# A change to a kernel

A Trainium2 kernel in raw Bass. Each change is traced through the code before it is run; then its result is given, and at the end why.

## The inputs

From the reference program:

~~~python
kernel_name = 'mk_decoder_preln_d2_seqx_r4_0ae1ba'
~~~

The reference program's inputs, by name, type and shape:

~~~text
x: float32 [2, 1024, 256]
ctx_1024: float32 [2, 77, 256]
mask_BxS2_bf0: bool [2, 77]
L0_attn_norm_w: float32 [256]
L0_attn_W_in: float32 [1024, 256]
L0_attn_conv_w: float32 [512, 1, 4]
L0_attn_conv_b: float32 [512]
L0_attn_W_x: float32 [192, 512]
L0_attn_W_dt: float32 [512, 64]
L0_attn_b_dt: float32 [512]
L0_attn_A_log: float32 [512, 64]
L0_attn_Dp: float32 [512]
L0_attn_W_out: float32 [256, 512]
L0_xattn_W_q: float32 [256, 256]
L0_xattn_W_k: float32 [256, 256]
L0_xattn_W_v: float32 [256, 256]
L0_xattn_W_o: float32 [256, 256]
L0_ffn_ln1_w: float32 [256]
L0_ffn_ln1_b: float32 [256]
L0_ffn_ln2_w: float32 [256]
L0_ffn_ln2_b: float32 [256]
L0_ffn_conv_w: float32 [256, 1, 3]
L0_ffn_attn_w: float32 [256, 768]
L0_ffn_proj_w: float32 [256, 256]
L0_ffn_router_w: float32 [256, 4]
L0_ffn_expert_wv: float32 [4, 256, 2048]
L0_ffn_expert_proj: float32 [4, 1024, 256]
L1_attn_w_qkv: float32 [768, 256]
L1_attn_w_proj: float32 [256, 256]
L1_attn_b_proj: float32 [256]
L1_xattn_W: float32 [256, 256]
L1_xattn_b: float32 [256]
L1_ffn_W1: float32 [1024, 256]
L1_ffn_b1: float32 [1024]
L1_ffn_W2: float32 [256, 1024]
L1_ffn_b2: float32 [256]
~~~

## The kernel

This version passes the check below. Parts that the changes do not touch are left out, as marked.

~~~python
import math
from contextlib import ExitStack
import concourse.bass as bass
from concourse import mybir
F32 = mybir.dt.float32
BF16 = mybir.dt.bfloat16
PART = mybir.dt.float32r
I32 = mybir.dt.int32
ALU = mybir.AluOpType
ACT = mybir.ActivationFunctionType
AX = mybir.AxisListType
P = 128
B, T, D = 2, 1024, 256
# ... lines 14 to 17 left out
CPB = T // W
DI, DS, DC, DR = 512, 64, 4, 64
CI = DI // P
PAIR = 2
DB = P // PAIR
G, NB = DS // PAIR, DI // DB
QT = W // P
# ... lines 25 to 27 left out
TAPS = 3
# ... lines 29 to 38 left out
        self.sem, self.base = sem, 0
# ... lines 40 to 53 left out
def spread(ap, k):
    p, n = ap.shape
    return ap.rearrange("p (a n) -> p a n", a=1).broadcast_to([p, k, n])
# ... lines 57 to 68 left out
def norm(k, src, dst, centre=True, eps=EPS, weight=None, bias=None, loads=(), later=(), later_in=None, fills=(),
         tiles=(), beside=(), out=None, arrives=None, then=None):
    nc, ps = k.nc, k.ps
# ... lines 72 to 78 left out
    with ExitStack() as ctx:
# ... lines 80 to 108 left out
        def _(pe):
# ... lines 110 to 156 left out
            for n, t in enumerate(tiles):
# ... lines 158 to 172 left out
                if t.after:
                    pe.wait_ge(went_by.sem, went_by.at(t.after))
# ... lines 175 to 180 left out
        def _(dve):
            def centre_chunk(c):
                dve.wait_ge(mean_ready.sem, mean_ready.at(c + 1))
                dve.tensor_tensor(chunk(dst, c), chunk(src, c), spread(ps[:, c, :], C),
# ... lines 185 to 194 left out
            def scale(c):
                dve.wait_ge(rstd_ready.sem, rstd_ready.at(c + 1))
                dve.tensor_tensor(chunk(dst, c), chunk(body, c), spread(rstd[:, c, :], C),
# ... lines 198 to 282 left out
        def _(pool):
            if arrives:
                arrives.fetch(pool)
            for n, (to, value) in enumerate(fills):
                pool.memset(to, value).then_inc(filled.sem, 1)
                pool.wait_ge(filled.sem, filled.at(n + 1))
            for c in range(BY_POOL):
# ... lines 290 to 292 left out
                pool.tensor_tensor(chunk(dst, c), chunk(body, c), spread(rstd[:, c, :], C),
# ... lines 294 to 308 left out
    filled.passed(len(fills))
# ... lines 310 to 318 left out
def norm_twice(k, src, once, twice, weight, bias, loads):
    nc, ps = k.nc, k.ps
# ... lines 321 to 326 left out
    with ExitStack() as ctx:
# ... lines 328 to 389 left out
        def _(dve):
            def centre(c):
                dve.wait_ge(mean_ready.sem, mean_ready.at(c + 1))
                dve.tensor_tensor(chunk(twice, c), chunk(src, c), spread(ps[:, c, :], C),
# ... lines 394 to 403 left out
            def scale_once(c):
                dve.wait_ge(rstd_ready.sem, rstd_ready.at(c + 1))
                dve.scalar_tensor_tensor(chunk(once, c), chunk(twice, c), -0.5, spread(rstd[:, c, 0, :], C),
                                         ALU.mult, ALU.mult).then_inc(once_ready.sem, 1)
            def scale_twice(c):
                dve.wait_ge(once_ready.sem, once_ready.at(c + 1))
                dve.tensor_tensor(chunk(twice, c), chunk(twice, c), spread(rstd[:, c, 1, :], C),
# ... lines 411 to 420 left out
        def _(pool):
            pool.wait_ge(moved.sem, moved.at(16 * len(loads)))
            pool.tensor_scalar(factor[:], weight, -0.5 / math.sqrt(1 + EPS), None, ALU.mult).then_inc(factor_ready.sem, 1)
            for c in range(BY_POOL):
                pool.wait_ge(once_ready.sem, once_ready.at(c + 1))
                pool.tensor_tensor(chunk(twice, c), chunk(twice, c), spread(rstd[:, c, 1, :], C),
# ... lines 427 to 437 left out
class Gathered:
# ... lines 439 to 443 left out
    def fetch(self, pool):
        per = W // P
        for c in range(NCH):
            pool.dma_start(self.rows[:, c * per:(c + 1) * per, :],
# ... lines 448 to 468 left out
class Projected:
# ... lines 470 to 475 left out
    def turn(self, pe, c):
        for m in range(C):
            prods = self.products(c, m)
            for i, (lhs, rhs) in enumerate(prods):
                mm = pe.matmul(self.k.ps[:, c + NCH * m, :], lhs, rhs, start=(i == 0), stop=(i == len(prods) - 1))
# ... lines 481 to 489 left out
class Tile:
    def __init__(self, products, engine, take, rows=P, cols=W, copies=(), chunk=None, after=0, needs=None,
                 completes=None):
        self.products, self.engine, self.take, self.rows, self.cols = products, engine, take, rows, cols
        self.copies, self.chunk, self.after, self.needs, self.completes = copies, chunk, after, needs, completes
def signals_taken(k):
    return {"act": k.sig("taken_act"), "dve": k.sig("taken_dve")}
def takes_of(tiles):
    done = {"act": 0, "dve": 0}
    count = []
    for t in tiles:
        done[t.engine] += 1
        count.append(done[t.engine])
# ... lines 503 to 507 left out
def take_tiles(eng, name, k, tiles, beside=()):
    summed, taken, went_by = k.sig("summed"), k.sig("taken_" + name), k.sig("went_by")
    own, went = 0, 0
    for n, t in enumerate(tiles):
# ... lines 512 to 514 left out
        if t.after:
            eng.wait_ge(went_by.sem, went_by.at(t.after))
# ... lines 517 to 528 left out
        self.fetch, self.normalise, self.tiles, self.needs = fetch, normalise, tiles, needs
        self.attended, self.pairs, self.fetches, self.by_dma = attended, pairs, fetches, by_dma
def project(k, tiles, banks=8, pending=None, beside=()):
    nc, ps = k.nc, k.ps
    own = len(tiles)
    if pending:
        tiles = tiles + pending.tiles
# ... lines 536 to 540 left out
    for t in tiles:
        done[t.engine] += 1
        count.append(done[t.engine])
# ... lines 544 to 546 left out
    with nc.Block() as block:
        @block.tensor
        def _(pe):
            for n, t in enumerate(tiles):
                if t.after:
                    pe.wait_ge(went_by.sem, went_by.at(t.after))
# ... lines 553 to 597 left out
    followed.passed(sum(len(t.copies) for t in tiles))
# ... lines 599 to 607 left out
def copy_to(dst, func=ACT.Copy, scale=1.0):
    return lambda eng, bank: eng.activation(dst, bank, func, scale=scale)
def dve_copy_to(dst):
# ... lines 611 to 631 left out
def opening(k, a, XN, rms_w, loads):
    nc, ps, X = k.nc, k.ps, k.X
# ... lines 634 to 649 left out
    with ExitStack() as ctx:
# ... lines 651 to 745 left out
        def _(dve):
            def centre(c):
                dve.wait_ge(mean_ready.sem, mean_ready.at(c + 1))
                dve.tensor_tensor(chunk(XN, c), chunk(X, c), spread(ps[:, c, :], C), ALU.subtract)\
# ... lines 750 to 758 left out
            def scale(c):
                dve.wait_ge(rstd_ready.sem, rstd_ready.at(c + 1))
                dve.tensor_tensor(chunk(XN, c), chunk(XN, c), spread(rstd[:, c, :], C), ALU.mult)\
# ... lines 762 to 787 left out
            dve.tensor_copy(k.ident16[:], k.ident[:]).then_inc(cast.sem, 1)
            dve.tensor_copy(k.late_key[:], masks[:, 0, :]).then_inc(cast.sem, 1)
# ... lines 790 to 805 left out
        def _(pool):
            for c in range(BY_POOL):
                pool.wait_ge(rstd_ready.sem, rstd_ready.at(c + 1))
                pool.tensor_tensor(chunk(XN, c), chunk(XN, c), spread(rstd[:, c, :], C), ALU.mult)\
# ... lines 810 to 827 left out
def mamba(k, a, zs, w_out):
    X = k.X
    with ExitStack() as ctx:
        room = [k.sb(n, [P, QT, NB, PAIR, DB], ctx=ctx) for n in ("dbu_even", "dbu_odd")]
        flat = [r[:, :, :, :, :].rearrange("p a b c d -> p (a b c d)") for r in room]
        XN = flat[0].rearrange("p (c n) -> p c n", c=C)
# ... lines 834 to 839 left out
        for b in range(B):
            with ExitStack() as bctx:
                mamba_batch(k, b, a, room, flat, w, zs, w_out, vec, A, diag, bctx)
def scan_weights(a, flat):
    sizes = (C * 2 * DI, CI * (DR + 2 * DS), DI)
    at = [sum(sizes[:n]) for n in range(4)]
# ... lines 846 to 849 left out
def mamba_batch(k, b, a, room, flat, w, zs, w_out, vec, A, diag, ctx):
# ... lines 851 to 857 left out
    with ExitStack() as c2:
        scan_inputs(k, b, flat, xn, w, vec, A, diag, zs, (zs, w_out) if b else None, du_t, b_t, near, room[0], c2)
    reload = []
    if b + 1 < B:
        reload = scan_weights(a, flat[1])[1]
        reload.append((flat[0][:, 0:C * T].rearrange("p (c n) -> p c n", c=C), k.xn_rows))
    with ExitStack() as c2:
        scan(k, b, A, room, du_t, b_t, near, diag, zs, reload, c2)
def out_products(zs, w_out, h, m):
    return [(w_out[:, c, m * P:(m + 1) * P], zs[:, c, h * W:(h + 1) * W]) for c in range(CI)]
def scan_inputs(k, b, flat, xn, w, vec, A, diag, zs, earlier, du_t, b_t, near, first_dbu, ctx):
    nc, ps = k.nc, k.ps
# ... lines 870 to 896 left out
    def by_dve(tile):
# ... lines 898 to 904 left out
    takes_dve = [t for t in order if by_dve(t)]
# ... lines 906 to 925 left out
        cols, n = slice(h * W, (h + 1) * W), h * SOFT
# ... lines 927 to 930 left out
    with nc.Block() as block:
        @block.tensor
        def _(pe):
            if b:
                pe.wait_ge(again.sem, again.at(16 * 4))
            for n, (kind, h, m) in enumerate(order):
                if n >= 8:
                    old = order[n - 8]
                    sem = taken_dve if by_dve(old) else taken
# ... lines 940 to 1170 left out
def scan(k, b, A, room, du_t, b_t, near, diag, zs, reload, ctx):
    nc, ps = k.nc, k.ps
# ... lines 1173 to 1176 left out
    MADE_AT = [sum(1 for n in range(SLICES) if max(0, n - 1) <= b) for b in range(NB)]
# ... lines 1178 to 1191 left out
    def count(signal, q, i, per, n):
        return i * per + signal.at(q * LOOPS * per + n)
# ... lines 1194 to 1201 left out
    def product(q, i, g, n, t):
# ... lines 1203 to 1207 left out
        return (room[(g + 1) % 2][:, t, :, n, :], du_t[:, chunk, :].rearrange("p (b d) -> p b d", d=DB),
                b_t[:, chunk, at(i * (GB * PAIR), (g + 1) * PAIR + n)])
    with nc.Block() as block:
# ... lines 1211 to 1237 left out
        def _(pool):
            def body(q, i):
                for quad in range(QUADS):
# ... lines 1241 to 1249 left out
                    pool.tensor_tensor(x, x, spread(c_bc[:, g, :], 4), ALU.mult).then_inc(weighed.sem, 1)
# ... lines 1251 to 1299 left out
        def _(pe):
            pe.sem_inc(turned.sem, 1)
            pe.sem_inc(summed.sem, RING)
            def skip(q):
# ... lines 1304 to 1306 left out
                for c in range(CI):
                    mm = pe.matmul(ps[:, ACC + c, :], diag[:, c, :], hs[:, U_SLOT, c, :], start=True, stop=False,
                                   skip_group_check=True)
                mm.then_inc(skipped.sem, 1)
            def turn(q, i, s):
# ... lines 1312 to 1315 left out
                for t in range(QT):
                    mm = pe.transpose(ps[:, DBU + s % RING, t * P:(t + 1) * P],
                                      room[g % 2][:, t, blk, :, :].rearrange("p n d -> p (n d)"), k.ident[:])
                mm.then_inc(turned.sem, 1)
            def sums(q, i, quad):
                pe.wait_ge(weighed.sem, count(weighed, q, i, QUADS, quad + 1))
                for j in range(4):
                    lo = j % 2 * DB
                    mm = pe.matmul(ps[lo:lo + DB, ACC + quad % 2 * 2 + j // 2, :], k.sel2[:, :],
                                   hs[:, quad % RING, j, :], start=False, stop=False, skip_group_check=True)
# ... lines 1326 to 1354 left out
class Job:
    def __init__(self, q, kk, v, out):
        self.q, self.kk, self.v, self.out, self.masked = q, kk, v, out, False
def attention(k, jobs, nk, causal, recip, root, lag, wo, ctx, beside=(), by_pe=0):
    nc, ps = k.nc, k.ps
# ... lines 1360 to 1363 left out
    for job in jobs:
        if not job.masked:
# ... lines 1366 to 1388 left out
        cols = slice(qc * W, (qc + 1) * W)
# ... lines 1390 to 1403 left out
    steps_of, ends = [], []
    for job in jobs:
        for qc in range(CPB):
            tiles = range(min(KT, (qc + 1) * W // P) if causal else KT)
            for group in range(GROUPS):
                for t in tiles:
                    steps_of.append((job, qc, group, t, max(0, t * P - qc * W) if causal else 0, t == 0,
                                     t == tiles[-1]))
                ends.append(len(steps_of))
    NS, NG = len(steps_of), len(ends)
    max_in = k.sig("max_in1")
    second = ends[NG // 2 - 1]
    in_time = [(n - lag) // 2 for n in range(NG) if n % 2 == 1 and n >= lag]
    with ExitStack() as c2:
# ... lines 1418 to 1420 left out
        def _(pe):
            def scores(s):
# ... lines 1423 to 1436 left out
                for j in range(4 if diag else 0):
                    m = 2 * s + j // 2
                    mm = pe.matmul(ps[:, 2 * (m % 3) + j % 2, first:first + P], k.ident16[:], k.early_query[:],
                                   start=False, stop=True, skip_group_check=True)
                    mm.then_inc(score.sem, 1)
            def sums(s):
                job, qc, group, t, first, opens, closes = steps_of[s]
                n = ends.index(next(e for e in ends if e > s))
# ... lines 1445 to 1449 left out
                for j in range(4):
                    mm = pe.matmul(ps[32 * j:32 * j + 32, 6 + n % 2, first:W], job.vh[:, group, j, t, :],
                                   prob[:, (2 * s + j // 2) % 4, j % 2, first:W],
                                   start=opens, stop=closes, skip_group_check=True)
# ... lines 1454 to 1484 left out
        def _(dve):
# ... lines 1486 to 1497 left out
            for n in range(NG):
                dve.wait_ge(used.sem, used.at(ends[n]))
# ... lines 1500 to 1552 left out
                wait_fetched(act, pair)
                total = recip[:, pair % SLOTS, :]
            else:
                total = ps[:, 2 * (pair - by_dma) + 1, :]
            act.activation(root[:, n, :], total, ACT.Abs_reciprocal_sqrt).then_inc(inverted.sem, 1)
            act.wait_ge(inverted.sem, inverted.at(2 * n + 1))
            act.activation(root[:, n, :], root[:, n, :], ACT.Square).then_inc(inverted.sem, 1)
    def normalise_late(dve, until=PAIRS, since=0):
        for n, pair in enumerate(late):
            if not since <= pair < until:
                continue
            e, qc, c = places[pair]
            x, total, inverse = jobs[e].q[:, c, qc * W:(qc + 1) * W], recip[:, pair % SLOTS, :], root[:, n, :]
            unscaled, sums_in = x, total
            if pair < by_dma:
                wait_fetched(dve, pair)
            else:
                unscaled, sums_in = [ps[:, 2 * (pair - by_dma) + w, :] for w in range(2)]
            dve.wait_ge(inverted.sem, inverted.at(2 * n + 2))
            dve.tensor_tensor(total, sums_in, inverse, ALU.mult).then_inc(refined.sem, 1)
            dve.wait_ge(refined.sem, refined.at(2 * n + 1))
            dve.scalar_tensor_tensor(inverse, total, 2.0, inverse, ALU.subtract, ALU.mult).then_inc(refined.sem, 1)
            dve.wait_ge(refined.sem, refined.at(2 * n + 2))
            dve.scalar_tensor_tensor(x, unscaled, -1.0, inverse, ALU.mult, ALU.mult).then_inc(attended.sem, 2)
    tiles, needs = [], []
    for e, job in enumerate(jobs):
        for h in range(CPB):
            for m in range(C):
                prods = [(wo[:, c, m * P:(m + 1) * P], job.q[:, c, h * W:(h + 1) * W]) for c in range(C)]
                tiles.append(Tile(prods, "dve", add_bank(job.out[:, m, h * W:(h + 1) * W])))
                needs.append((e * CPB + h + 1) * C)
    fetches = [(fetched_pool[s], len(range(s, by_pool, SLOTS))) for s in range(SLOTS)]
    return Pending(None if by_pe else lambda sp: fetch_sums(sp, fetched, PAIRS - 1), invert_late, normalise_late,
                   len(late), tiles, needs, attended, PAIRS,
                   fetches, by_dma)
class MaxRows:
    def __init__(self, k, jobs, negmax, rows, max_in):
        self.k, self.jobs, self.negmax, self.rows, self.max_in = k, jobs, negmax, rows, max_in
        self.tiles = T // P
        self.part = len(jobs) * self.tiles // 2
        self.banks = self.part // 4
    def turn(self, pe, part, bank):
        for n in range(self.part):
            at = part * self.part + n
            mm = pe.transpose(self.k.ps[0:H, bank + n // 4, n % 4 * P:(n % 4 + 1) * P],
                              self.negmax[:, at // self.tiles, at % self.tiles, :], self.k.ident[:])
        return mm
    def copy(self, dve, part, bank):
        at = slice(part * self.part * P, (part + 1) * self.part * P)
        return dve.tensor_copy(self.rows[:].rearrange("p e t -> p (e t)")[:, at],
                               self.k.ps[0:H, bank:bank + self.banks, :].rearrange("p a b -> p (a b)"))
    def put_rows(self, sp, part):
        e, first = part * self.part // self.tiles, part * self.part % self.tiles * P
        cols = slice(first, first + self.part * P)
        for group in range(H // 4):
            c, par = divmod(group, 2)
            spare = 16 * (1 - par)
            sp.dma_start(self.jobs[e].qx[spare:P:32, par, c, cols], self.rows[4 * group:4 * group + 4, e, cols])\
              .then_inc(self.max_in[part].sem, 16)
def maxima(k, jobs, nk, causal, prob, negmax, later, ctx):
    nc, ps = k.nc, k.ps
    TILES = T // P
    STRIPS = 4
    masked_act, masked_dve, v_spread = k.sig("masked_act"), k.sig("masked_dve"), k.sig("v_spread")
    scored, maxed, turned, joined = k.sig("scored"), k.sig("maxed"), k.sig("turned"), k.sig("max_joined")
    max_in = later.max_in
    WIDE = [t for t in range(TILES) if (t + 1) * P > W] if causal else []
    first_wide = WIDE[0] if WIDE else TILES
    NJ = len(jobs)
    to_mask = [job for job in jobs if not job.masked]
    fills = []
    for e in range(NJ):
        for t in range(TILES):
            n = (t + 1) * P if causal else nk
            for o in range(0, n, W):
                m = min(W, n - o)
                per = 4 if m <= W // 4 else 2 if m <= W // 2 else 1
                for g in range(0, 4, per):
                    fills.append((e, t, o, m, W // per, range(g, g + per), causal and o + m == n))
    PART = NJ * TILES // 2
    early = 2 + max(f for f, (e, t, *_) in enumerate(fills) if e * TILES + t < PART)
    fills.insert(early, None)
    NF = len(fills)
    scores_to = [STRIPS * sum(len(fill[5]) for fill in fills[:f + 1] if fill) for f in range(NF)]
    with ExitStack() as c2:
        far = k.sb("negmax_far", [P, NJ, TILES, H], ctx=c2)
        block = c2.enter_context(nc.Block())
        @block.scalar
        def _(act):
            for job in to_mask:
                act.activation(job.qx[:, 0], job.q, ACT.Copy, scale=k.heads[:, 0:1]).then_inc(masked_act.sem, 1)
                act.activation(job.kx[:, 0], job.kk, ACT.Identity, scale=k.heads[:, 2:3],
                               bias=k.heads[:, 4:5]).then_inc(masked_act.sem, 1)
        @block.gpsimd
        def _(pool):
            if to_mask:
                pool.wait_ge(masked_act.sem, masked_act.at(2 * NJ))
                pool.wait_ge(masked_dve.sem, masked_dve.at(2 * NJ))
            for e, job in enumerate(jobs):
                pool.memset(job.vh[:], 1.0).then_inc(v_spread.sem, 1)
                pool.wait_ge(v_spread.sem, v_spread.at(5 * e + 1))
                for group in range(H // 4):
                    c, par = divmod(group, 2)
                    pool.tensor_copy(job.vh[:, group, :, :, 0:DK],
                                     job.v[:].rearrange("p t (c j r d) -> p c r j t d", c=C, j=4, r=2)[:, c, par])\
                        .then_inc(v_spread.sem, 1)
            if nk < P:
                pool.wait_ge(v_spread.sem, v_spread.at(5 * NJ))
                pool.memset(prob[64:P, :, :, :], 0.0).then_inc(v_spread.sem, 1)
        @block.tensor
        def _(pe):
            for f, fill in enumerate(fills):
                if fill is None:
                    pe.wait_ge(maxed.sem, maxed.at(f - 1))
                    later.turn(pe, 0, STRIPS * (f % 2)).then_inc(turned.sem, 1)
                    continue
                e, t, o, m, room, groups, masked = fill
                qx, kx = jobs[e].qx, jobs[e].kx
                if to_mask and (t, o, groups[0]) == (0, 0, 0):
                    pe.wait_ge(masked_act.sem, masked_act.at(2 * e + 2))
                    pe.wait_ge(masked_dve.sem, masked_dve.at(2 * e + 2))
                if f >= 2:
                    pe.wait_ge(maxed.sem, maxed.at(f - 1))
                for n, group in enumerate(groups):
                    c, par = divmod(group, 2)
                    at = n * room
                    for j in range(STRIPS):
                        strip = slice(32 * j, 32 * j + 32)
                        mm = pe.matmul(ps[:, STRIPS * (f % 2) + j, at:at + m], qx[strip, par, c, t * P:(t + 1) * P],
                                       kx[strip, par, c, o:o + m], start=True, stop=True)
                        if not masked:
                            mm.then_inc(scored.sem, 1)
                    for j in range(STRIPS if masked else 0):
                        pe.matmul(ps[:, STRIPS * (f % 2) + j, at + m - P:at + m], k.ident16[:], k.late_key[:],
                                  start=False, stop=True, skip_group_check=True).then_inc(scored.sem, 1)
        @block.vector
        def _(dve):
            for job in to_mask:
                dve.tensor_scalar(job.qx[:, 1], job.q, k.heads[:, 1:2], None, ALU.mult).then_inc(masked_dve.sem, 1)
                dve.tensor_scalar(job.kx[:, 1], job.kk, k.heads[:, 3:4], k.heads[:, 5:6], ALU.mult, ALU.add)\
                   .then_inc(masked_dve.sem, 1)
            for f, fill in enumerate(fills):
                if fill is None:
                    dve.wait_ge(turned.sem, turned.at(1))
                    later.copy(dve, 0, STRIPS * (f % 2)).then_inc(maxed.sem, 1)
                    continue
                e, t, o, m, room, groups, _ = fill
                per = len(groups)
                banks = ps[:, STRIPS * (f % 2):STRIPS * (f % 2) + STRIPS, 0:per * room]\
                    .rearrange("p j (g n) -> p j g n", g=per)
                to = (far if o else negmax)[:, e, t, :].rearrange("p (g j) -> p j g", j=STRIPS)
                dve.wait_ge(scored.sem, scored.at(scores_to[f]))
                dve.tensor_reduce(to[:, :, groups[0]:groups[0] + per], banks[:, :, :, 0:m], AX.X, ALU.max,
                                  negate=True).then_inc(maxed.sem, 1)
            if WIDE:
                dve.wait_ge(maxed.sem, maxed.at(NF))
                near = negmax[:, :, first_wide:TILES, :]
                dve.tensor_tensor(near, near, far[:, :, first_wide:TILES, :], ALU.min).then_inc(joined.sem, 1)
        @block.sync
        def _(sp):
            sp.wait_ge(maxed.sem, maxed.at(early + 1))
            later.put_rows(sp, 0)
            sp.wait_ge(max_in[0].sem, max_in[0].at(16 * H // 4))
        c2.pop_all().close()
    masked_act.passed(2 * len(to_mask))
    masked_dve.passed(2 * len(to_mask))
    v_spread.passed(NJ * (H // 4 + 1) + (1 if nk < P else 0))
    scored.passed(scores_to[-1])
    maxed.passed(NF)
    joined.passed(1 if WIDE else 0)
    turned.passed(1)
    max_in[0].passed(16 * H // 4)
def add_bank(x):
    return lambda eng, bank: eng.tensor_tensor(x, x, bank, ALU.add)
def cross(k, a, zs, w_out):
    X = k.X
    with ExitStack() as ctx:
        XN = k.sb("XN", [P, C, N], ctx=ctx)
        w = [k.sb(n, [P, C, D], ctx=ctx) for n in ("wq", "wk", "wv", "wo")]
        cx = k.sb("cx", [P, C, B * S2], ctx=ctx)
        recip = k.sb("recip", [P, B * CPB * C, W], ctx=ctx)
        root = k.sb("recip_root", [P, 4, W], ctx=ctx)
        jobs, tiles = [], []
        for b in range(B):
            kk = k.sb("kk", [P, C, S2], ctx=ctx)
            v = k.sb("v", [P, 1, D], ctx=ctx)
            job = Job(k.sb("q", [P, C, T], ctx=ctx)[:], kk[:], v, X[:, :, b * T:(b + 1) * T])
            job.qx = k.sb("qx", [P, 2, C, T], ctx=ctx)
            job.kx = k.sb("kx", [P, 2, C, S2], ctx=ctx)
            job.masked = True
            jobs.append(job)
        def queries(job, m, cols):
            def take(act, bank):
                act.activation(job.qx[:, 0, m, cols], bank, ACT.Copy, scale=k.heads[:, 0:1])
                return act.activation(job.qx[:, 1, m, cols], bank, ACT.Copy, scale=k.heads[:, 1:2])
            return take
        def keys(job, m):
            def take(dve, bank):
                dve.tensor_scalar(job.kx[:, 0, m, :], bank, k.heads[:, 2:3], k.heads[:, 4:5], ALU.mult, ALU.add)
                return dve.tensor_scalar(job.kx[:, 1, m, :], bank, k.heads[:, 3:4], k.heads[:, 5:6], ALU.mult, ALU.add)
            return take
        steps(k, "chain", [("dve", lambda e, job=job: e.memset(job.v[:], 0.0)) for job in jobs])
        for b, job in enumerate(jobs):
            for h in range(CPB):
                for m in range(C):
                    prods = [(w[0][:, c, m * P:(m + 1) * P], XN[:, c, b * T + h * W:b * T + (h + 1) * W])
                             for c in range(C)]
                    tiles.append(Tile(prods, "act", queries(job, m, slice(h * W, (h + 1) * W)), chunk=b * CPB + h))
        for b, job in enumerate(jobs):
            for m in range(C):
                prods = [(w[1][:, c, m * P:(m + 1) * P], cx[:, c, b * S2:(b + 1) * S2]) for c in range(C)]
                tiles.append(Tile(prods, "dve", keys(job, m), cols=S2))
            prods = [(cx[:, c, b * S2:(b + 1) * S2], w[2][:, c, :]) for c in range(C)]
            tiles.append(Tile(prods, "dve", dve_copy_to(job.v[0:S2, 0, :]), rows=S2, cols=D))
        norm(k, X, XN, loads=[(cx[:], a["ctx"])] + [(t[:], a["cross_" + n]) for t, n in zip(w, "qkvo")], tiles=tiles,
             arrives=Projected(k, tuple(range(NCH - CPB, NCH)), lambda c, m: out_products(zs, w_out, c - (NCH - CPB), m)))
        pending = attention(k, jobs, S2, False, recip, root, 9, w[3], ctx, by_pe=2)
        project(k, [], pending=pending)
def decoder(k, a, out):
    X = k.X
    with ExitStack() as ctx:
        H2 = k.sb("H2", [P, C, N], ctx=ctx)
        vec = k.sb("ffn_vec", [P, C, 4 + TAPS], ctx=ctx)
        with ExitStack() as c1:
            HN = k.sb("HN", [P, C, N], ctx=c1)
            w = k.sb("w_attn", [P, C, 3 * D], ctx=c1)
            swap = k.sb("swap", [P, P], ctx=c1)
            wo = k.sb("w_proj", [P, C, D], ctx=c1)
            rope = k.sb("rope", [P, 2, T], ctx=c1)
            norm_twice(k, X, H2, HN, vec[:, :, 0], vec[:, :, 1],
                       [(vec[:], a["ffn_vec"]), (w[:], a["ffn_attn"]), (wo[:], a["ffn_proj"]), (rope[:], a["rope"]),
                        (swap[:], a["swap"]), (k.empty[:, D:D + 1], a["no_token"])])
            qs = [k.sb("q", [P, C, T], ctx=c1) for b in range(B)]
            recip = k.sb("recip", [P, 2, W], ctx=c1)
            root = k.sb("recip_root", [P, 1, W], ctx=c1)
            hc = [k.sb("hc", [P, C, T], ctx=c1) for b in range(B)]
            pending = None
            for b in range(B):
                with ExitStack() as c2:
                    pending = causal_batch(k, b, HN, hc, H2, vec, w, wo, swap, rope, qs[b], recip, root, pending, c2)
            project(k, [], pending=pending)
        room = [k.sb(n, [P, size], ctx=ctx)[:, :]
                for n, size in (("hn_then_ff", C * N), ("rows_then_linear", C * N + N // P))]
        w1, w2 = room[0][:, 0:C * FF], room[0][:, C * FF:C * FF + FF // P * D]
        sizes = (C * 3 * D, C * D, C, P)
        at = [sum(sizes[:n]) for n in range(len(sizes) + 1)]
        w, wo, bias, same = [room[1][:, at[n]:at[n + 1]] for n in range(len(sizes))]
        w, wo = w.rearrange("p (c n) -> p c n", c=C), wo.rearrange("p (c n) -> p c n", c=C)
        experts(k, a, H2, vec, room[0].rearrange("p (c n) -> p c n", c=C), room[1].rearrange("p (t d) -> p t d", d=D + 1),
                [(w, a["lin_qkv"]), (w1, a["ff_w1"]), (w2, a["ff_w2"]), (wo, a["lin_proj"]),
                 (bias, a["lin_bias"]), (same, a["same_head"])])
        t1, t2 = (k.sb(n, [P, size], PART, ctx=ctx)[:, :] for n, size in (("ff_t1", C * FF), ("ff_t2", FF // P * D)))
        linear(k, w, wo, bias, same, w1, w2, t1, t2, H2[:, :, :].rearrange("p c n -> p (c n)")[:, 0:C * FF])
        cross_one(k, a)
        feed_forward(k, a, t1, t2, room[0].rearrange("p (f n) -> p f n", n=W), out)
def taps(HN, hc, vec, b):
    ops = []
    for h in range(CPB):
        lo, hi = h * W, (h + 1) * W
        for c in range(C):
            x, y = HN[:, c, b * T:(b + 1) * T], hc[b][:, c, :]
            ops.append(lambda e, c=c, x=x, y=y, lo=lo, hi=hi: e.tensor_scalar(
                y[:, lo:hi], x[:, lo:hi], vec[:, c, 6:7], None, ALU.mult))
            for d in (1, 2):
                ops.append(lambda e, c=c, x=x, y=y, d=d, lo=max(lo, d), hi=hi: e.scalar_tensor_tensor(
                    y[:, lo:hi], x[:, lo - d:hi - d], vec[:, c, 6 - d:7 - d], y[:, lo:hi], ALU.mult, ALU.add))
    return ops
def causal_batch(k, b, HN, hcs, H2, vec, w, wo, swap, rope, q, recip, root, pending, ctx):
    kk = k.sb("kk", [P, C, T], ctx=ctx)
    v = k.sb("v", [P, T // P, D], ctx=ctx)
    job = Job(q[:], kk[:], v, H2[:, :, b * T:(b + 1) * T])
    job.qx = k.sb("qx", [P, 2, C, T], ctx=ctx)
    job.kx = k.sb("kx", [P, 2, C, T], ctx=ctx)
    job.masked = True
    hc = hcs[b]
    PER_HALF = C * TAPS
    with ExitStack() as c2:
        crossed = k.sb("crossed_qk", [P, 2, C, W], ctx=c2)
        def rotate(x, y, cols):
            def take(e, bank):
                e.tensor_tensor(x, bank, rope[:, 0, cols], ALU.mult)
                return e.tensor_tensor(y, bank, rope[:, 1, cols], ALU.mult)
            return take
        def query(x, m, cols, par):
            return lambda e: e.activation(job.qx[:, par, m, cols], x, ACT.Copy, scale=k.heads[:, par:par + 1])
        def key(x, m, cols, par):
            return lambda e: e.activation(job.kx[:, par, m, cols], x, ACT.Identity, scale=k.heads[:, 2 + par:3 + par],
                                          bias=k.heads[:, 4 + par:5 + par])
        tiles = []
        for h in range(CPB):
            cols = slice(h * W, (h + 1) * W)
            first = len(tiles)
            for n, dst in enumerate((q, kk)):
                for m in range(C):
                    prods = [(w[:, c, n * D + m * P:n * D + (m + 1) * P], hc[:, c, cols]) for c in range(C)]
                    tiles.append(Tile(prods, "dve", rotate(dst[:, m, cols], crossed[:, n, m, :], cols),
                                      after=0 if b else PER_HALF * (h + 1)))
            for t in range(4 * h, 4 * h + 4):
                prods = [(hc[:, c, t * P:(t + 1) * P], w[:, c, 2 * D:3 * D]) for c in range(C)]
                tiles.append(Tile(prods, "act", copy_to(v[:, t, :]), cols=D, after=0 if b else PER_HALF * (h + 1)))
            for n, (dst, masked) in enumerate(((q, query), (kk, key))):
                for m in range(C):
                    x = dst[:, m, cols]
                    tiles.append(Tile([(swap[:], crossed[:, n, m, :])], "dve", add_bank(x), needs=first + n * C + m,
                                      copies=[masked(x, m, cols, par) for par in range(2)]))
        project(k, tiles, pending=pending, beside=taps(HN, hcs, vec, 0) if b == 0 else ())
    return attention(k, [job], T, True, recip, root, 3, wo, ctx,
                     beside=taps(HN, hcs, vec, b + 1) if b + 1 < B else (), by_pe=0 if b + 1 < B else 1)
def experts(k, a, H2, vec, HN, rows, late):
    nc, ps, X = k.nc, k.ps, k.X
    FT = FF // P
    TT = N // P
    NT = TT + E_ - 1
    with ExitStack() as ctx:
        wv = k.sb("w_wv", [P, E_ * C * 2 * FF], ctx=ctx)
        wp = k.sb("w_down", [P, E_ * FT * D], ctx=ctx)
        wr = k.sb("w_router", [P, C, E_], ctx=ctx)
        before = k.sb("before", [P, P], ctx=ctx)
        counts = k.sb("tile_counts", [P, TT + NT + P], ctx=ctx)
        slot = k.slot
        slot_f = k.sb("slot_f", [P, TT], ctx=ctx)
        ids = k.sb("token_ids", [P, TT], ctx=ctx)
        expert = k.sb("tile_expert", [1, NT + 1], I32, ctx=ctx)
        xs = k.xs.rearrange("(s p) d -> p s d", p=P)
        weights_in = k.sig("weights_in")
        norm(k, H2, HN, weight=vec[:, :, 2], bias=vec[:, :, 3],
             loads=[(wr[:], a["router"]), (before[:], a["before"]), (counts[:], a["tile_counts"]),
                    (ids[:], a["token_ids"]),
                    (xs, k.empty[:].rearrange("p (a d) -> p a d", a=1).broadcast_to([P, NT, D + 1]))],
             later=[(wv[:], a["expert_wv"]), (wp[:], a["expert_proj"])], later_in=weights_in)
        sort_tokens(k, X, H2, HN, wr, before, counts, ids, rows, slot, slot_f, expert)
        with ExitStack() as c2:
            run_tiles(k, wv, wp, rows, slot, slot_f, counts[:, TT + NT:], expert, weights_in, NT, late, c2)
        weights_in.passed(32)
def sort_tokens(k, X, H2, HN, wr, before, counts, ids, rows, slot, slot_f, expert):
    nc, ps = k.nc, k.ps
    TT = N // P
    NT = TT + E_ - 1
    with ExitStack() as ctx:
        best = k.sb("best", [P, TT], ctx=ctx)
        free = k.sb("free", [P, TT], ctx=ctx)
        pick = k.sb("pick", [P, TT, E_], ctx=ctx)
        ones = k.sb("ones", [P, P], ctx=ctx)
        upto = k.sb("upto", [P, E_, TT], ctx=ctx)
        over = k.sb("over", [P, E_, TT], ctx=ctx)
        tiles_of = k.sb("tiles_of", [P, E_], ctx=ctx)
        tiles_upto = k.sb("tiles_upto", [P, E_], ctx=ctx)
        place = k.sb("place", [P, E_, TT], ctx=ctx)
        past = k.sb("past", [1, NT, E_ - 1], ctx=ctx)
        expert_f = k.sb("expert_f", [1, NT], ctx=ctx)
        id_in_row = k.sig("id_in_row")
        logits_ready, picked, counted = k.sig("logits_ready"), k.sig("picked"), k.sig("counted")
        turned, rows_in, sorting, added = k.sig("turned"), k.sig("rows_in"), k.sig("sorting"), k.sig("added")
        logits = ps[:, 0, 0:TT * E_].rearrange("p (t e) -> p t e", e=E_)
        rank = ps[:, 1, 0:TT * E_].rearrange("p (t e) -> p e t", e=E_)
        total = ps[:, 1, TT * E_:2 * TT * E_].rearrange("p (t e) -> p e t", e=E_)
        steps_taken = 0
        with nc.Block() as block:
            @block.tensor
            def _(pe):
                for t in range(TT):
                    for c in range(C):
                        mm = pe.matmul(logits[:, t, :], HN[:, c, t * P:(t + 1) * P], wr[:, c, :],
                                       start=(c == 0), stop=(c == C - 1))
                mm.then_inc(logits_ready.sem, 1)
                def turn(g):
                    if g >= 6:
                        pe.wait_ge(rows_in.sem, rows_in.at(g - 5))
                    for t in (2 * g, 2 * g + 1):
                        for c in range(C):
                            mm = pe.transpose(ps[:, 2 + g % 6, (t % 2) * D + c * P:(t % 2) * D + (c + 1) * P],
                                              HN[:, c, t * P:(t + 1) * P], k.ident[:])
                    mm.then_inc(turned.sem, 1)
                for g in range(TT // 2):
                    turn(g)
                pe.wait_ge(picked.sem, picked.at(1))
                flat = pick[:].rearrange("p t e -> p (t e)")
                pe.matmul(ps[:, 1, 0:TT * E_], before[:], flat, start=True, stop=True)
                pe.matmul(ps[:, 1, TT * E_:2 * TT * E_], ones[:], flat, start=True, stop=True).then_inc(counted.sem, 1)
            @block.scalar
            def _(act):
                for g in range(TT // 2):
                    act.wait_ge(turned.sem, turned.at(g + 1))
                    act.activation(rows[:, 2 * g:2 * g + 2, 0:D], ps[:, 2 + g % 6, :].rearrange("p (t d) -> p t d", t=2),
                                   ACT.Copy).then_inc(rows_in.sem, 1)
            @block.gpsimd
            def _(pool):
                pool.tensor_copy(rows[:, :, D:D + 1], ids[:, 0:TT].rearrange("p (t a) -> p t a", a=1))\
# ... lines 1941 to 1992 left out
class Beat:
    def __init__(self, i, c):
        self.i, self.c = i, c
    def times(self, per, extra=0):
        return per * self.c + extra if self.i is None else self.i * (2 * per) + (per * self.c + extra)
    def wait(self, eng, signal, per, extra):
        if self.i is not None or per * self.c + extra > 0:
            eng.wait_ge(signal.sem, self.times(per, signal.base + extra))
    def next(self, n=1):
        return Beat(self.i, self.c + n)
def run_tiles(k, wv, wp, rows, slot, slot_f, places, expert, weights_in, NT, late, ctx):
    nc, ps = k.nc, k.ps
# ... lines 2005 to 2035 left out
    with nc.Block() as block:
# ... lines 2037 to 2077 left out
        def _(pe):
# ... lines 2079 to 2107 left out
            def down_half(tile, h, e):
# ... lines 2109 to 2111 left out
                for f in range(HT):
                    mm = pe.matmul(ps[:, OUT, 0:D], hid_t[:, h, f, :],
                                   wp[:, bass.ds(e * (FT * D) + (h * HT + f) * D, D)],
                                   start=(h == 0 and f == 0), stop=(h == 1 and f == HT - 1), skip_group_check=True)
# ... lines 2116 to 2119 left out
            def body(tile, p, before, now, after):
                opens = tile.i is None and tile.c == 0
                if after is not None and not opens:
# ... lines 2123 to 2127 left out
                if after is not None and not opens:
                    gate_value(tile.next(), 1 - p, 0, after)
                down_half(tile, 0, now)
                turn_hidden(tile, 1)
                if opens:
                    turn_x(tile.next(), 1 - p)
                    gate_value(tile.next(), 1 - p, 0, after)
# ... lines 2135 to 2208 left out
def linear(k, w, wo, bias, same, w1, w2, t1, t2, space):
    nc, ps, X = k.nc, k.ps, k.X
    with ExitStack() as ctx:
        XN = k.sb("XN", [P, C, N], ctx=ctx)
# ... lines 2213 to 2216 left out
        tiles = []
        for h in range(NCH):
            for t in range(h * W // P, (h + 1) * W // P):
                x = [XN[:, c, t * P:(t + 1) * P] for c in range(C)]
                tiles.append(Tile([(x[c], w[:, c, D:2 * D]) for c in range(C)], "act",
                                  copy_to(kt[:, t, :], ACT.Relu), cols=D, chunk=h))
                tiles.append(Tile([(x[c], w[:, c, 2 * D:3 * D]) for c in range(C)], "dve",
                                  lambda e, bank, t=t: e.tensor_copy(
                                      vt[:, t, :, 0:P], bank.rearrange("p (c n) -> p c n", c=C)), cols=D, chunk=h))
            for m in range(C):
                prods = [(w[:, c, m * P:(m + 1) * P], XN[:, c, h * W:(h + 1) * W]) for c in range(C)]
                tiles.append(Tile(prods, "act", copy_to(q[:, m, h * W:(h + 1) * W], ACT.Relu), chunk=h))
# ... lines 2229 to 2231 left out
        tiles.insert(SCALE, Tile([(k.inv[:], s[:])], "dve", lambda e, bank: e.tensor_scalar(
            r[:], bank, D / (D * FF), 1e-8, ALU.mult, ALU.max), cols=2, after=2))
# ... lines 2234 to 2238 left out
        norm(k, X, XN, fills=[(vt[:, :, :, P:P + 1], 1.0)], tiles=tiles, beside=beside,
# ... lines 2240 to 2247 left out
        tiles = []
        for b in range(B):
            for c in range(C):
                tok = range(b * T // P, (b + 1) * T // P)
                tiles.append(Tile([(kt[:, t, c * P:(c + 1) * P], vt[:, t, c, :]) for t in tok], "dve", by_head(b, c),
# ... lines 2253 to 2323 left out
def cross_one(k, a):
    nc, ps, X = k.nc, k.ps, k.X
    G = W // P
    with ExitStack() as ctx:
        XN = k.sb("XN", [P, C, N], ctx=ctx)
# ... lines 2329 to 2342 left out
        tiles = []
        for h in range(NCH):
            for m in range(C):
                prods = [(w[:, c, m * P:(m + 1) * P], XN[:, c, h * W:(h + 1) * W]) for c in range(C)]
                tiles.append(Tile(prods, "act", relu(xp[:, m, h * W:(h + 1) * W], m), chunk=h))
        for m in range(C):
            tiles.append(Tile([(w[:, c, m * P:(m + 1) * P], cx[:, c, :]) for c in range(C)], "act",
                              relu(yp[:, m, :], m), cols=B * S2))
        norm(k, X, XN, loads=[(w[:], a["one_w"]), (bias[:], a["one_bias"]), (cx[:], a["ctx"]),
                              (ct[0:S2, :, :], a["ctx_rows"])]
             + [(mask_in[:, b, :], a["mask"][b:b + 1, :].broadcast_to([P, S2])) for b in range(B)], fills=[(pt[:], 0.0)], tiles=tiles)
        scored, shifted, exped, weighed = k.sig("one_scored"), k.sig("one_shifted"), k.sig("one_exp"), k.sig("one_weighed")
# ... lines 2355 to 2359 left out
        with nc.Block() as block:
            @block.tensor
            def _(pe):
                def scores(h):
# ... lines 2364 to 2369 left out
                    mm.then_inc(scored.sem, 1)
# ... lines 2371 to 2377 left out
                def values(h):
# ... lines 2379 to 2388 left out
                for h in range(NCH):
                    turn(h)
                    if h:
                        values(h - 1)
                values(NCH - 1)
# ... lines 2394 to 2408 left out
            def _(dve):
                def shift(h):
                    dve.wait_ge(scored.sem, scored.at(h + 1))
# ... lines 2412 to 2446 left out
        for s in (scored, shifted, exped, weighed, turned, copied):
# ... lines 2448 to 2460 left out
class FeedForward:
    PARTS, LAG, RING, BANKS, SLOTS = 2, 3, 4, 4, 6
# ... lines 2463 to 2470 left out
    def multiply(self, pe, centred, newton):
        k, FT = self.k, self.FT
        def first(g):
# ... lines 2474 to 2480 left out
            prods = [(c, part) for c in range(C) for part in range(self.PARTS)]
            for c, part in prods:
                mm = pe.matmul(k.ps[:, g % self.BANKS, :], self.w1[:, c * FF + f * P:c * FF + (f + 1) * P],
                               self.x_parts[:, h % 2, part, c, :], start=((c, part) == prods[0]),
                               stop=((c, part) == prods[-1]))
# ... lines 2486 to 2566 left out
def feed_forward(k, a, w1, w2, hid, out):
    with ExitStack() as ctx:
        XN = k.sb("XN", [P, C, N], ctx=ctx)
# ... lines 2570 to 2580 left out
def build(nc, a, out, stages=None):
    ctx = ExitStack()
    with ctx:
        k = Core(nc, ctx)
        k.ps = ctx.enter_context(nc.psum_tensor("ps", [P, 8, W], F32))
# ... lines 2586 to 2595 left out
        k.ident16 = k.sb("ident16", [P, P], BF16)
        k.late_key = k.sb("late_key", [P, P], BF16)
# ... lines 2598 to 2693 left out
~~~

## The check

Each version is built for the chip and then run in the instruction-level simulator with its race detector on. The run must end, and the outputs must be finite and agree with the reference within bounds. A version can fail by a data race, a semaphore race, a deadlock, NaN or inf, wrong values, a read of memory that it has not written, or a refusal by the build. The simulator fills memory that was never written with NaN and refuses most reads of bytes that still belong to an earlier tile.

## Change 1, to the kernel above

~~~diff
--- before.py
+++ after.py
@@ -1633,7 +1633,7 @@
     early = 2 + max(f for f, (e, t, *_) in enumerate(fills) if e * TILES + t < PART)
     fills.insert(early, None)
     NF = len(fills)
-    scores_to = [STRIPS * sum(len(fill[5]) for fill in fills[:f + 1] if fill) for f in range(NF)]
+    scores_to = [STRIPS * sum(1 if fill[6] else len(fill[5]) for fill in fills[:f + 1] if fill) for f in range(NF)]
     with ExitStack() as c2:
         far = k.sb("negmax_far", [P, NJ, TILES, H], ctx=c2)
         block = c2.enter_context(nc.Block())
@@ -1682,9 +1682,11 @@
                                        kx[strip, par, c, o:o + m], start=True, stop=True)
                         if not masked:
                             mm.then_inc(scored.sem, 1)
-                    for j in range(STRIPS if masked else 0):
-                        pe.matmul(ps[:, STRIPS * (f % 2) + j, at + m - P:at + m], k.ident16[:], k.late_key[:],
-                                  start=False, stop=True, skip_group_check=True).then_inc(scored.sem, 1)
+                per = len(groups)
+                for j in range(STRIPS if masked else 0):
+                    ends = ps[:, STRIPS * (f % 2) + j, 0:per * room].rearrange("p (g n) -> p g n", g=per)[:, :, m - P:m]
+                    pe.matmul(ends, k.ident16[:], spread(k.late_key[:], per),
+                              start=False, stop=True, skip_group_check=True).then_inc(scored.sem, 1)
         @block.vector
         def _(dve):
             for job in to_mask:
~~~

### Trace

1. The diff has two hunks, both in `maxima`.
- Hunk 1: `scores_to` counts one unit of `STRIPS` for a masked fill (`fill[6]`) instead of `len(fill[5])`. It touches the waits on `scored` and `scored.passed`.
- Hunk 2: the mask matmuls leave the group loop. One matmul per strip now writes `ends`, a `[P, per, P]` view of bank `STRIPS * (f % 2) + j`, from `spread(k.late_key[:], per)`, with `start=False`.

2. Constants. `ps` is `[P, 8, W]` in F32 and a bank holds 512 fp32, so W is taken as 512; `range(4 * h, 4 * h + 4)` per half agrees. `masked` is `causal and o + m == n`. The call of `maxima` is left out; `causal_batch` passes `T, True` to `attention`, which gives TILES = 8 and n = (t + 1) * 128. In `cross`, `causal` is False, no fill is masked, and both hunks reduce to the old code.

3. Fills of the causal case.
- t = 0: m = 128, per = 4, room = 128, one masked fill, groups 0..3.
- t = 1: m = 256, per = 2, room = 256, two masked fills.
- t = 2, 3: m = 384, 512, per = 1, four masked fills each.
- t = 4: o = 0 gives four unmasked fills; o = 512 gives m = 128, per = 4, masked.
- t = 5: o = 512 gives m = 256, per = 2, two masked fills.
- t = 6, 7: o = 512 gives m = 384, 512, per = 1.

4. Does the count on `scored` still match? A masked fill now increments only on its four mask matmuls, since the score matmuls increment under `if not masked`. `scores_to` gives 4 at f = 0, 8 and 12 for t = 1, then 16. Unmasked fills have per = 1 here and add 4. The `None` fill is skipped by `if fill` in the sum and by `continue` on PE. Total: 11 real fills for t = 0..3, 5 + 6 + 8 + 8 = 27 for t = 4..7, so 38 × 4 = 152 on both sides, which `scored.passed(scores_to[-1])` records.

5. Is the reduce ordered after all writes? `dve.wait_ge(scored.sem, scored.at(scores_to[f]))` is met by the fourth mask matmul, the last PE instruction of fill f. The Trainium skill, PSUM — Partial Sum Buffer, states that matmuls start and complete in program order. Bank reuse stays behind `pe.wait_ge(maxed.sem, maxed.at(f - 1))`, which neither hunk removes. Only PE increments `scored`, so each wait value has one meaning.

6. Operands. At t = 0, `ends` is columns 0..511 as 4 × 128; at t = 1, columns 128..255 and 384..511. Each lies in one bank with at most 512 columns. The moving operand is bf16 in SBUF, steps `[row, 0, 1]`, partitions from dim 0, at most 512 elements. `late_key` is written in `opening` by `dve.tensor_copy(k.late_key[:], masks[:, 0, :])` and was read at this place before. On a zero step in a matmul's moving operand the Trainium skill does not say, so a refusal stays open.

7. Do the mask matmuls still add? The score matmul is `pe.matmul(ps[:, STRIPS * (f % 2) + j, at:at + m], ..., start=True, stop=True)`. The Trainium skill, PSUM — Partial Sum Buffer, states that a first matmul clears the written-bits of the whole 2 KiB bank on the quadrants it writes, and that a matmul without that flag overwrites where the bit is clear. These outputs cover all 128 partitions.

8. Fill f = 0, bank 0. Group 0 clears the bank and sets columns 0..127. Group 1 clears it again and sets 128..255; group 2 sets 256..383; group 3 clears and sets 384..511. In the old order each mask followed its own group, while that group's bits were set. Now the mask arrives after group 3: it adds on 384..511 and overwrites 0..383 with `late_key` alone. The scores of groups 0..2 are lost, for 12 of 16 heads.

9. Other fills. At t = 1, f = 1, bank 4: the second group clears the bits of 0..255, so columns 128..255, the diagonal block of the first group, are overwritten; columns 0..127 keep their scores. t = 4 and t = 5 repeat this in `far`. Fills with per = 1 (t = 2, 3, 6, 7) behave as before.

10. What reaches the output? `tensor_reduce(..., ALU.max, negate=True)` at t = 0 takes the maximum over mask values, not scores. If the mask is 0 for allowed keys, the shift becomes 0 there; for t = 1, 4, 5 the maximum omits the diagonal block and includes 0. `put_rows` places the rows in a spare partition of `qx`, so they act as the softmax shift in the recomputed scores. A per-row shift cancels between numerator and sum unless the exponential overflows or the sum vanishes. The mask values, the exponential, the score scale and the inputs are in lines left out.

11. Does the shift error stay harmless? The printed lines show normalised inputs (`norm_twice`) and a division by the sum (`Abs_reciprocal_sqrt`, `Square`, one refinement). An fp32 exponential overflows near 88. Nothing printed bounds the scores, yet this kernel spends a whole pass on exact maxima, which points to inputs with large scores. With shift 0 and a large score, `prob` becomes inf and the normalised result NaN.

12. Weighing. Counts, order and bounds close in steps 4 to 6. The overwrite of step 8 is certain on every schedule and gives wrong maxima. Ahead of it stands only a possible refusal of the zero-step operand or the multi-group output. The wrong shift either cancels, giving a pass, or overflows, giving NaN or inf; finite wrong values need a narrow middle range. The forecast is overflow to NaN or inf, with a pass the next candidate.

Verdict before the run: it produces NaN or inf (chance of passing: 36 in 100).

### Result

The version produced NaN or inf.

~~~text
NonfiniteError: dt.float32@ps_set:[[4096, 128], [1, 1024]]_acted has 113 nonfinite elements, 0.086212158203125%
~~~

## Trying a fix

Steps 8 and 9 found it; steps 10 and 11 lead to the 113 nonfinite elements. The pattern of 128 partitions by 1024 columns, two banks of `ps`, is likely `attention`'s exponential. A masked fill's later groups must not clear earlier groups' bits before the joint mask adds.

~~~diff
--- before.py
+++ after.py
@@ -1680,5 +1680,6 @@
                         strip = slice(32 * j, 32 * j + 32)
                         mm = pe.matmul(ps[:, STRIPS * (f % 2) + j, at:at + m], qx[strip, par, c, t * P:(t + 1) * P],
-                                       kx[strip, par, c, o:o + m], start=True, stop=True)
+                                       kx[strip, par, c, o:o + m], start=(n == 0 or not masked), stop=True,
+                                       skip_group_check=(n > 0 and masked))
                         if not masked:
                             mm.then_inc(scored.sem, 1)
~~~

Group 0 clears the bank's bits; later groups find their own disjoint columns clear, overwrite them and set the bits. The single mask matmul per strip then adds on every group. The counts on `scored`, the waits and the space stay as they were, and unmasked fills keep their flags. A new risk is the check's view of a score matmul with `start=False`, for which `skip_group_check` is given as at the mask. A hidden second fault seems unlikely. Chance of passing: 93 in 100.

The patched version passed the check.

The patched version passed, so the outputs are finite and agree with the reference; it was not run on a chip. The patch cures the fault: one clear of the bank opens a masked fill, and the merged mask adds on every group. Nothing of the change is given up. That the exponential in `attention` held the nonfinite values rests on left-out lines. `skip_group_check` was not tested alone, so its need is not proven.

## Why change 1 failed

The deciding rule is in the Trainium skill, PSUM — Partial Sum Buffer: a first matmul clears the written-bits of its whole bank on the quadrants it writes, and a later matmul without that flag overwrites where the bit is clear. Before the change each mask directly followed its own group; later clears dropped bits, not data. The page gives the bank-wide clear as measured on trn2 with no error raised, so a chip would get the same wrong maxima (not run).

The trace in hindsight. Step 8 decided it, following the bits of bank 0 through four clears, and step 9 holds for the other fills. The sums of step 4 recount: 11 + 27 = 38 fills, and 38 × 4 = 152. Step 2 inferred W = 512 and the unprinted call of `maxima`. Steps 10 and 11 rested on left-out lines, and step 11 guessed large scores from the existence of the maxima pass; the message confirms nonfinite values, not the zero shift assumed. The runs settle the refusal left open in step 6: the build accepted the zero-step operand and the multi-group output, and the patched version, which keeps both, passed. Step 10 is too wide where it speaks of the maximum at t = 0 and of the diagonal block at t = 1, 4 and 5: by step 8 only the groups before the last of a masked fill lose their scores, and the last group keeps its own plus the mask. Of the two outcomes that step 12 names, the run ended in the nonfinite one that it forecast.

To carry over. When a `start=False` matmul is moved or merged across groups that share a PSUM bank, list every `start=True` matmul into that bank and those quadrants between the write it must add to and its new position. Any such matmul turns the add into an overwrite on the columns that neither it nor a later matmul writes.
